# A change to a kernel

A Trainium2 kernel in Tile for eight cores. Each change is traced through the code before it is run; then its result is given, and at the end why.

## The inputs

From the reference program:

~~~python
kernel_name = 'mk_adaln_d1_jaxref_r8_56bee1'
~~~

The reference program's inputs, by name, type and shape, before any split over the cores:

~~~text
L0_attn_x: bfloat16 [1, 2048, 256]
L0_attn_q_w: bfloat16 [256, 256]
L0_attn_k_w: bfloat16 [256, 256]
L0_attn_v_w: bfloat16 [256, 256]
L0_attn_g_w: bfloat16 [256, 256]
L0_attn_out_w: bfloat16 [256, 256]
L0_attn_fc1_w: bfloat16 [256, 1024]
L0_attn_fc1_b: bfloat16 [1024]
L0_attn_fc2_w: bfloat16 [1024, 256]
L0_attn_fc2_b: bfloat16 [256]
L0_attn_retn_norm_w: bfloat16 [256]
L0_attn_final_norm_w: bfloat16 [256]
L0_ffn_gate_w: bfloat16 [16, 256]
L0_ffn_expert_gate_up: bfloat16 [16, 352, 256]
L0_ffn_expert_down: bfloat16 [16, 256, 176]
L0_ffn_shared_gate_up: bfloat16 [1408, 256]
L0_ffn_shared_down: bfloat16 [256, 704]
L0_ffn_shared_gate_vec: bfloat16 [1, 256]
L0_c: bfloat16 [1, 256]
L0_wmod: bfloat16 [256, 1536]
~~~

## The kernel

This version passes the check below.

~~~python
import contextlib
import numpy as np
import ml_dtypes
import concourse.bass as bass
import concourse.tile as tile
from concourse import mybir
AF = mybir.ActivationFunctionType
ALU = mybir.AluOpType
AX = mybir.AxisListType
BF = mybir.dt.bfloat16
F32 = mybir.dt.float32
ALL8 = ("core_a", "core_b", "hbm")
GROUPS = [list(range(8))]
H, DH, T, EPS = 16, 16, 256, 1e-5
def input_shard_spec():
    return {
        "L0_attn_x": (None, ALL8, None),
        "L0_ffn_expert_gate_up": (ALL8, None, None),
        "L0_ffn_expert_down": (ALL8, None, None),
        "L0_ffn_shared_down": (None, ALL8),
    }
def _constants():
    bf = ml_dtypes.bfloat16
    gam = 1.0 - 2.0 ** (-5.0 - np.arange(H, dtype=np.float64))
    angle = 1.0 / 10000.0 ** np.linspace(0.0, 1.0, DH // 2)
    angle = np.concatenate([angle, angle])
    pos = np.arange(2048, dtype=np.float64)
    cos = np.cos(pos[:, None] * angle)
    sin = np.sin(pos[:, None] * angle)
    sgn = np.where(np.arange(DH) < DH // 2, -1.0, 1.0)
    loc = pos % T
    vdec = 0.25 * gam[None, :] ** (-loc[:, None])
    s = (1.0 - gam[None, :] ** (pos[:, None] + 1)) / (1.0 - gam[None, :])
    invf2 = s * gam[None, :] ** (-2.0 * loc[:, None]) / 16.0
    def shard(t):
        return np.ascontiguousarray(t.reshape(8, 2, 128, 32).transpose(0, 2, 1, 3).reshape(8, 128, 64))
    tab = shard(np.concatenate([vdec, invf2], axis=1)).astype(np.float32)
    cs = shard(np.concatenate([cos, sin * sgn], axis=1)).astype(bf).view(np.float32)
    ws = np.zeros((8, 128, 256))
    for r in range(8):
        for rp in range(r):
            for h in range(H):
                for d in range(DH):
                    ws[r, rp * 16 + d, (h // 8) * 128 + (h % 8) * 16 + d] = gam[h] ** (T * (r - rp))
    mine = np.concatenate([tab, cs, np.ascontiguousarray(ws.astype(bf)).view(np.float32)], axis=2)
    ident = np.eye(128)
    causal = (np.arange(128)[None, :] >= np.arange(128)[:, None]).astype(np.float64)
    bd = np.zeros((128, 136))
    for h in range(8):
        bd[h * 16:(h + 1) * 16, h * 17:(h + 1) * 17] = 1.0
    common = np.ascontiguousarray(np.concatenate([ident, causal, bd], axis=1).astype(bf)).view(np.float32)
    qm = np.zeros((128, 2), np.float32)
    par = (np.arange(128) // 16) % 2
    qm[:, 0] = par == 0
    qm[:, 1] = par == 1
    common = np.concatenate([common, qm], axis=1)
    return (np.ascontiguousarray(mine), np.ascontiguousarray(common))
def kernel(tc, ins, outs):
    with tc.manual_schedule():
        _body(tc, ins, outs)
def _body(tc, ins, outs):
    nc = tc.nc
    out = outs[0]
    mine_np, common_np = _constants()
    mine_d = nc.inline_tensor(mine_np, name="c_mine")
    common_d = nc.inline_tensor(common_np, name="c_common")
    def I(n):
        return ins[n]
    def row(n):
        return I(n).rearrange("(a n) -> a n", a=1)
    with tc.sbuf_pool(name="w", bufs=1) as P, tc.sbuf_pool(name="t2", bufs=2) as P2, \
            tc.sbuf_pool(name="t8", bufs=16) as P8, tc.tile_pool(name="dr", bufs=1, space=bass.MemoryType.DRAM) as PD, \
            tc.psum_pool(name="ptp", bufs=2) as PT, tc.psum_pool(name="pmm", bufs=4) as PM, \
            tc.psum_pool(name="pacc", bufs=2) as PA, contextlib.ExitStack() as stack:
        def psT(shape, name, dt=BF):
            return PT.tile(shape, dt, name=name, tag="tp")
        def psM(shape, name):
            return PM.tile(shape, F32, name=name, tag="mm")
        def psA(shape, name):
            return PA.tile(shape, F32, name=name, tag="acc")
        def load(eng, dst, src):
            return eng.dma_start(out=dst, in_=src)
        TT, TS, STT = nc.vector.tensor_tensor, nc.vector.tensor_scalar, nc.vector.scalar_tensor_tensor
        ACT = nc.scalar.activation
        MM = nc.tensor.matmul
        PLT = nc.gpsimd.tensor_tensor
        I32 = mybir.dt.int32
        R2 = range(2)
        def after(b, a):
            tc.add_manual_dep(b.ins, a.ins.name, mybir.DependencyInfo(mybir.DependencyClass.NoSync, mybir.DependencyReason.DATA),
                              reason="order")
        wz = P.tile([128, 512], BF, name="wz")
        nc.vector.memset(wz[:], 0.0)
        ones = P.tile([128, 128], BF, name="ones")
        nc.vector.memset(ones[:], 1.0)
        rows = P.tile([1, 768], BF, name="rows")
        x = P.tile([128, 2, 256], BF, name="x")
        for i in R2:
            load(nc.sync if i == 0 else nc.scalar, x[:, i, :], I("L0_attn_x")[0, i * 128:(i + 1) * 128, :])
        pid = nc.sync.partition_id()
        load(nc.gpsimd, rows[0:1, 0:256], I("L0_c")[:, :])
        load(nc.gpsimd, rows[0:1, 256:512], row("L0_attn_retn_norm_w"))
        load(nc.gpsimd, rows[0:1, 512:768], row("L0_attn_final_norm_w"))
        wmod = P.tile([128, 2, 1536], BF, name="wmod")
        wm = I("L0_wmod").rearrange("(k p) n -> p k n", p=128)
        common = P.tile([128, 198], F32, name="common")
        load(nc.scalar, common[:, 0:64], common_d[:, 0:64])
        load(nc.sync, wmod[:, :, 0:512], wm[:, :, 0:512])
        nc.scalar.preload_act_table(AF.Silu)
        cb16 = common[:, 0:196].bitcast(BF)
        ident, causal, bdm = cb16[:, 0:128], cb16[:, 128:256], cb16[:, 256:392]
        qm = common[:, 196:198]
        w4 = P.tile([128, 2, 1024], BF, name="w4")
        for n, nm in enumerate(["q", "k", "v", "g"]):
            if n == 2:
                cm = P.tile([128, 224], F32, name="cm")
                load(nc.sync, cm[:], mine_d[bass.ds(pid, 1)].rearrange("a p c -> (a p) c"))
                load(nc.sync, common[:, 64:198], common_d[:, 64:198])
            load(nc.sync, w4[:, :, n * 256:(n + 1) * 256], I("L0_attn_%s_w" % nm).rearrange("(k p) n -> p k n", p=128))
        tab = cm[:, 0:64].rearrange("p (i c) -> p i c", i=2)
        cs = cm[:, 64:96].bitcast(BF).rearrange("p (i c) -> p i c", i=2)
        ws = cm[:, 96:224].bitcast(BF)
        egu = I("L0_ffn_expert_gate_up").rearrange("e (g f) h -> (e g) f h", g=2)
        guA = P.tile([128, 4, 256], BF, name="guA")
        load(nc.sync, guA[:], egu[:, 0:128, :].rearrange("q f h -> f q h"))
        guB = P.tile([96, 2, 256], BF, name="guB")
        for e in R2:
            load(nc.sync, guB[48 * e:48 * e + 48], egu[2 * e:2 * e + 2, 128:176, :].rearrange("g f h -> f g h"))
        shg = P.tile([88, 2, 256], BF, name="shg")
        load(nc.sync, shg[:], I("L0_ffn_shared_gate_up").rearrange("(g f) h -> f g h", g=2)[bass.ds(pid * 88, 88)])
        load(nc.sync, wmod[:, :, 512:1536], wm[:, :, 512:1536])
        wout = P.tile([128, 2, 256], BF, name="wout")
        load(nc.sync, wout[:], I("L0_attn_out_w").rearrange("(k p) n -> p k n", p=128))
        fc1 = P.tile([128, 2, 1024], BF, name="fc1")
        fc2 = P.tile([128, 8, 256], BF, name="fc2")
        dn = P.tile([128, 4, 176], BF, name="dn")
        shd = P.tile([128, 2, 88], BF, name="shd")
        b1r = P.tile([128, 1024], BF, name="b1r")
        nc.gpsimd.memset(b1r[:], 0.0)
        b2r = P.tile([1, 256], BF, name="b2r")
        gw = P.tile([17, 256], BF, name="gw")
        def late_loads():
            load(nc.gpsimd, b1r[0:1], row("L0_attn_fc1_b"))
            load(nc.sync, shd[:], I("L0_ffn_shared_down").rearrange("(b p) i -> p b i", p=128))
            load(nc.sync, b2r[:], row("L0_attn_fc2_b"))
            load(nc.sync, gw[0:16], I("L0_ffn_gate_w")[:, :])
            load(nc.sync, dn[:], I("L0_ffn_expert_down").rearrange("e (b p) i -> p (e b) i", p=128))
            load(nc.sync, gw[16:17], I("L0_ffn_shared_gate_vec")[:, :])
        mhalf = P.tile([128, 2], F32, name="mhalf")
        nc.vector.memset(mhalf[:], -0.5)
        onef = P.tile([128, 1], F32, name="onef")
        nc.vector.memset(onef[:], 1.0)
        tiny = P.tile([128, 1], F32, name="tiny")
        nc.vector.memset(tiny[:], 1e-30)
        x1s = P.tile([128, 256], F32, name="x1s")
        root = 16.0 * np.sqrt(EPS)
        hi = float(np.float32(ml_dtypes.bfloat16(root)))
        epss = [P.tile([1, 1], BF, name="eps%d" % j) for j in R2]
        nc.vector.memset(epss[0][:], hi)
        nc.vector.memset(epss[1][:], float(root - hi))
        r8 = P.tile([128, 2, 8], F32, name="r8")
        nc.vector.memset(r8[:], -3.0e38)
        mine2 = P.tile([96, 2, 256], BF, name="mine2")
        nc.vector.memset(mine2[64:96, 1, :], 0.0)
        mine = P.tile([128, 4, 448], BF, name="mine")
        nc.vector.memset(mine[:, :, 440:448], 0.0)
        dummy = psM([128, 512], "dummy")
        for j in range(7):
            MM(dummy[:], lhsT=wz[:, 0:128], rhs=wz[:], start=True, stop=True)
        sall = P.tile([128, 272], BF, name="sall")
        wall = P.tile([128, 8, 4, 448], BF, name="wall")
        dall = P.tile([128, 8, 512], BF, name="dall")
        rall = P.tile([128, 6, 512], BF, name="rall")
        every = [P.tile([128, 8, 256], BF, name="every")]
        ev1 = P.tile([128, 8, 256], BF, name="ev")
        cc = stack.enter_context(tc.collective(
            replica_groups=GROUPS, shared_outs=[sall[:], wall[:], dall[:], rall[:], every[0][:], ev1[:]], sems=8))
        def transpose2(p, src):
            for k in R2:
                nc.tensor.transpose(p[:, k, :], src[:, k * 128:(k + 1) * 128], ident)
        PC = nc.vector.tensor_copy
        mv = P.tile([128, 2, 2], F32, name="mv1")
        sts = [P2.tile([128, 6], F32, name="l1st") for i in R2]
        ves = [P2.tile([128, 1], F32, name="ve1") for i in R2]
        rs1 = P.tile([128, 2], F32, name="rs1")
        for i in R2:
            nc.vector.bn_stats(sts[i][:], x[:, i, :])
            nc.vector.bn_aggr(mv[:, i, :], sts[i][:])
            TS(ves[i][:], mv[:, i, 1:2], EPS, None, op0=ALU.add)
            PLT(rs1[:, i:i + 1], ves[i][:], mhalf[:, 0:1], op=ALU.pow)
        late_loads()
        pcb = psM([128, 2], "pcb")
        for k in R2:
            MM(pcb[:, k:k + 1], lhsT=rows[:, k * 128:(k + 1) * 128], rhs=ones[0:1, 0:1], start=(k == 0), stop=(k == 1), skip_group_check=True)
        scc = P.tile([128, 2], BF, name="scc")
        ACT(scc[:], pcb[:], AF.Silu)
        scb = P.tile([128, 2, 128], BF, name="scb")
        nc.scalar.copy(scb[:], scc[:].unsqueeze(2).to_broadcast([128, 2, 128]))
        mc = P.tile([128, 8], F32, name="mc")
        def column(c, ps=psM):
            pn = ps([128, 2], "wcol")
            for n in R2:
                MM(pn[:, n:n + 1], lhsT=rows[:, 256 * c + n * 128:256 * c + n * 128 + 128], rhs=ones[0:1, 0:1], start=(n == 0),
                   stop=(n == 1), skip_group_check=True)
            PC(mc[:, 2 + 2 * c:4 + 2 * c], pn[:])
        column(1)
        dummy = psM([128, 512], "dummy")
        MM(dummy[:, 0:256], lhsT=wz[:, 0:128], rhs=wz[:, 0:256], start=True, stop=True)
        xh = P.tile([128, 2, 256], BF, name="xh")
        def norm1(i):
            TS(xh[:, i, :], x[:, i, :], mv[:, i, 0:1], rs1[:, i:i + 1], op0=ALU.subtract, op1=ALU.mult)
        norm1(0)
        pc = psM([128, 4], "modc")
        for n in range(4):
            for k in R2:
                MM(pc[:, n:n + 1], lhsT=wmod[:, k, n * 128:(n + 1) * 128], rhs=scc[:, k:k + 1],
                   start=(n == 0 and k == 0), stop=(n == 3 and k == 1), skip_group_check=True)
        xts = []
        ab = P.tile([128, 4], F32, name="ab")
        am = P.tile([128, 4], F32, name="am")
        for i in R2:
            p = psT([128, 2, 128], "xhT")
            if i == 1:
                STT(ab[:, 0:2], pc[:, 2:4], 1.0, mc[:, 4:6], op0=ALU.add, op1=ALU.mult)
                TT(ab[:, 2:4], pc[:, 0:2], mc[:, 4:6], op=ALU.mult)
                ACT(am[:, 0:2], pc[:, 2:4], AF.Identity, bias=onef[:])
                nc.scalar.copy(am[:, 2:4], pc[:, 0:2])
                norm1(1)
            transpose2(p, xh[:, i, :])
            xts.append(p)
            if i == 0:
                MM(dummy[:], lhsT=wz[:, 0:128], rhs=wz[:], start=True, stop=True)
        hT = P.tile([128, 2, 2, 128], BF, name="hT")
        qkb = P.tile([128, 2, 32, 2, 8], BF, name="qkb")
        qk = P.tile([128, 2, 512], BF, name="qk")
        vv = P.tile([128, 2, 16, 17], BF, name="vv")
        sg = P.tile([128, 2, 256], BF, name="sg")
        rst = P.tile([128, 2], F32, name="rst")
        rsq = P.tile([128, 2], F32, name="rsq")
        ss1 = P.tile([128, 2], F32, name="ss1")
        invf = P.tile([128, 2, 16], F32, name="invf")
        pqk, pvg = [], []
        hmT = P.tile([128, 2, 2, 128], BF, name="hmT")
        for i in R2:
            for k in R2:
                TS(hT[:, i, k, :], xts[i][:, k, :], ab[:, k:k + 1], ab[:, 2 + k:3 + k], op0=ALU.mult, op1=ALU.add)
        for k in R2:
            ACT(hmT[:, 0, k, :], xts[0][:, k, :], AF.Identity, bias=am[:, 2 + k:3 + k], scale=am[:, k:k + 1])
        for k in R2:
            TS(hmT[:, 1, k, :], xts[1][:, k, :], am[:, k:k + 1], am[:, 2 + k:3 + k], op0=ALU.mult, op1=ALU.add)
        sqs = []
        for i in R2:
            sq = P2.tile([128, 2, 128], BF, name="sqT")
            TT(sq[:], hmT[:, i], hmT[:, i], op=ALU.mult)
            sqs.append(sq)
        for i in R2:
            pq = psA([128, 512], "pqk")
            for k in R2:
                MM(pq[:], lhsT=hT[:, i, k, :], rhs=w4[:, k, 0:512], start=(k == 0), stop=(k == 1))
            pqk.append(pq)
        def wide(k, g, pt=None):
            pt = psT([128, 448], "wT") if pt is None else pt
            for e in R2:
                nc.tensor.transpose(pt[:, e * 128:(e + 1) * 128], guA[:, 2 * e + g, k * 128:(k + 1) * 128], ident)
            nc.tensor.transpose(pt[:, 256:352], guB[:, g, k * 128:(k + 1) * 128], ident[0:96, 0:96])
            nc.tensor.transpose(pt[:, 352:440], shg[:, g, k * 128:(k + 1) * 128], ident[0:88, 0:88])
            return pt
        def wide_out(k, g, pt, cp=nc.scalar.copy):
            cp(mine[:, k * 2 + g, 0:440], pt[:, 0:440])
        def project_vg(i):
            pv = psM([128, 512], "pvg")
            for k in R2:
                MM(pv[:], lhsT=hT[:, i, k, :], rhs=w4[:, k, 512:1024], start=(k == 0), stop=(k == 1))
            pvg.append(pv)
        project_vg(0)
        pss = psT([128, 2], "pss", F32)
        for i in R2:
            for k in R2:
                MM(pss[:, i:i + 1], lhsT=sqs[i][:, k, :], rhs=ones[:, 0:1], start=(i == 0 and k == 0), stop=(i == 1 and k == 1),
                   skip_group_check=True)
        project_vg(1)
        w00 = wide(0, 0)
        def evac_qk(i):
            nc.scalar.copy(qkb[:, i], pqk[i][:].rearrange("p (h j a) -> p h a j", h=32, a=2))
        def rms1():
            TS(ss1[:], pss[:], 1.0 / 256.0, EPS, op0=ALU.mult, op1=ALU.add)
        def rotary(i):
            q4 = qkb[:, i]
            m1 = P2.tile([128, 32, 16], BF, name="m1")
            m2 = P2.tile([128, 32, 2, 8], BF, name="m2")
            (TT if i == 0 else PLT)(m1[:], q4.rearrange("p h a j -> p h (a j)"), cs[:, i, 0:16].unsqueeze(1).to_broadcast([128, 32, 16]), op=ALU.mult)
            yield
            for par in R2:
                TT(m2[:, :, par, :], q4[:, :, 1 - par, :],
                   cs[:, i, 16 + par * 8:24 + par * 8].unsqueeze(1).to_broadcast([128, 32, 8]), op=ALU.mult)
            yield
            TT(qk[:, i, :], m1[:].rearrange("p h d -> p (h d)"), m2[:].rearrange("p h a j -> p (h a j)"), op=ALU.add)
            yield
            TT(vv[:, i, :, 0:16], pvg[i][:, 0:256].rearrange("p (h d) -> p h d", d=16),
               vdr[:, i].unsqueeze(2).to_broadcast([128, 16, 16]), op=ALU.mult)
            yield
        def silu_g(i):
            ACT(sg[:, i, :], pvg[i][:, 256:512], AF.Silu, scale=rst[:, i:i + 1])
        evac_qk(0)
        evac_qk(1)
        wide_out(0, 0, w00)
        rot = [rotary(0), rotary(1)]
        next(rot[0])
        next(rot[1])
        next(rot[0])
        rms1()
        PLT(rst[:], ss1[:], mhalf[:], op=ALU.pow)
        PLT(vv[:, :, :, 16], tab[:, :, 0:16], rst[:].unsqueeze(2).to_broadcast([128, 2, 16]), op=ALU.mult)
        PLT(invf[:], tab[:, :, 16:32], ss1[:].unsqueeze(2).to_broadcast([128, 2, 16]), op=ALU.mult)
        next(rot[0])
        nc.vector.reciprocal(rsq[:], ss1[:])
        next(rot[1])
        vdr = P.tile([128, 2, 16], F32, name="vdr")
        TT(vdr[:], tab[:, :, 0:16], rsq[:].unsqueeze(2).to_broadcast([128, 2, 16]), op=ALU.mult)
        column(2, psA)
        next(rot[0])
        next(rot[1])
        next(rot[1])
        def send_wall(k):
            inc = cc.remote_dma_broadcast_einops(wall[:, :, 2 * k:2 * k + 2].rearrange("p r a f -> p r (a f)"),
                                                 mine[:, 2 * k:2 * k + 2].rearrange("p a f -> p (a f)"),
                                                 remote_sem=cc.sems[1 + k], repeat="R p f -> S p R f")
            cc.wait_inc(cc.sems[1 + k], inc, acquire=[wall[:, :, 2 * k:2 * k + 2]])
        pSf = psA([128, 512], "pS")
        pS = pSf[0:16, 0:272].rearrange("p (h c) -> p h c", c=17)
        def warm_into(t, n):
            for j in range(n):
                MM(t[:], lhsT=wz[:, 0:128], rhs=wz[:], start=True, stop=True)
        qeos = [P2.tile([128, 2, 2, 128], BF, name="qeo") for i in R2]
        kTs = [P2.tile([128, 2, 128], BF, name="kT") for i in R2]
        As = [P2.tile([128, 4, 2, 2, 128], BF, name="A") for i in R2]
        po = [None, None]
        def state(i):
            for h in range(16):
                MM(pS[:, h, :], lhsT=qk[:, i, 256 + h * 16:272 + h * 16], rhs=vv[:, i, h, :],
                   start=(i == 0 and h == 0), stop=(i == 1 and h == 15), skip_group_check=True)
        def qkT(i):
            pt = psT([128, 4, 128], "qkT")
            for b in range(4):
                nc.tensor.transpose(pt[:, b, :], qk[:, i, b * 128:(b + 1) * 128], ident)
            return pt
        def score_mm(i, pr_):
            psc = psM([128, 2, 2, 128], "psc")
            for hf in R2:
                MM(psc[:, hf], lhsT=kTs[i][32 * pr_:32 * pr_ + 32, hf, :], rhs=qeos[i][32 * pr_:32 * pr_ + 32, hf, :, :],
                   start=(hf == 0), stop=(hf == 1), tile_position=(32 * pr_, 0), skip_group_check=True)
            return psc
        def score(i, pr_, eng):
            mask(i, pr_, eng, score_mm(i, pr_))
        def mask(i, pr_, eng, psc):
            A = As[i]
            if eng == "v":
                TT(A[:, pr_].rearrange("p a b c -> p (a b) c"), psc[:].rearrange("p a b c -> p (a b) c"),
                   causal.unsqueeze(1).to_broadcast([128, 4, 128]), op=ALU.mult)
            else:
                araw = P2.tile([128, 4, 128], BF, name="araw")
                nc.scalar.copy(araw[:], psc[:].rearrange("p a b c -> p (a b) c"))
                nc.gpsimd.affine_select(A[:, pr_].rearrange("p a b c -> p (a b) c"), araw[:], pattern=[[0, 4], [1, 128]],
                                        compare_op=ALU.is_ge, fill=0.0, base=0, channel_multiplier=-1)
        po0f = []
        def new_po(i, n=0):
            t = psA([128, 512], "po")
            warm_into(t, n)
            po0f.append(t)
            po[i] = t[:, 0:272].rearrange("p (h c) -> p h c", c=17)
        def av(i, pr_):
            if po[i] is None:
                new_po(i)
            for hf in R2:
                for par in R2:
                    h = hf * 8 + pr_ * 2 + par
                    MM(po[i][:, h, :], lhsT=As[i][:, pr_, hf, par, :], rhs=vv[:, i, h, :], start=(pr_ == 0 and hf == 0 and par == 0),
                       stop=False, skip_group_check=True)
        def carry(i, st, last):
            for hf in R2:
                dst = po[i][:, hf * 8:hf * 8 + 8, :].rearrange("p h c -> p (h c)")
                for par in R2:
                    MM(dst, lhsT=qeos[i][:, hf, par, :], rhs=st[:, hf, :], start=False, stop=last and hf == 1 and par == 1,
                       skip_group_check=True)
        def warm(n, ps=None):
            d = psT([128, 512], "warm", F32) if ps is None else ps([128, 512], "warm")
            for j in range(n):
                MM(d[:], lhsT=wz[:, 0:128], rhs=wz[:], start=True, stop=True)
        TSQ = lambda i, a, pt: TS(qeos[i][:, :, a, :], pt[:, 0:2, :], qm[:, a:a + 1], None, op0=ALU.mult)
        ASQ = lambda i, a, pt: ACT(qeos[i][:, :, a, :], pt[:, 0:2, :], AF.Copy, scale=qm[:, a:a + 1])
        pt0 = qkT(0)
        nc.scalar.copy(kTs[0][:], pt0[:, 2:4, :])
        ASQ(0, 0, pt0)
        ASQ(0, 1, pt0)
        warm_into(pSf, 4)
        silu_g(0)
        silu_g(1)
        state(0)
        state(1)
        smine = P.tile([16, 272], BF, name="smine")
        nc.scalar.copy(smine[:], pSf[0:16, 0:272])
        p00 = score_mm(0, 0)
        p01 = score_mm(0, 1)
        p02 = score_mm(0, 2)
        pt1 = qkT(1)
        nc.scalar.copy(kTs[1][:], pt1[:, 2:4, :])
        p03 = score_mm(0, 3)
        bd0 = P.tile([128, 2, 136], BF, name="bd0")
        pb = psA([128, 2, 136], "pbd0")
        for hf in R2:
            MM(pb[:, hf, :], lhsT=qk[:, 0, 256 + hf * 128:384 + hf * 128],
               rhs=vv[:, 0, hf * 8:hf * 8 + 8, :].rearrange("p h c -> p (h c)"), start=(hf == 0), stop=(hf == 1), skip_group_check=True)
        mask(0, 0, "v", p00)
        inc = cc.remote_dma_broadcast_einops(sall[:], smine[:], remote_sem=cc.sems[0], repeat="R p f -> S (R p) f")
        cc.wait_inc(cc.sems[0], inc, acquire=[sall[:]])
        nc.gpsimd.memset(fc1[:, 0, 0:1], 0.0)
        load(nc.sync, fc1[:], I("L0_attn_fc1_w").rearrange("(k p) n -> p k n", p=128))
        load(nc.sync, fc2[:], I("L0_attn_fc2_w").rearrange("(k p) n -> p k n", p=128))
        mask(0, 1, "a", p01)
        mask(0, 2, "v", p02)
        new_po(0, 3)
        mask(0, 3, "v", p03)
        TT(bd0[:], pb[:], bdm.unsqueeze(1).to_broadcast([128, 2, 136]), op=ALU.mult)
        ASQ(1, 0, pt1)
        ASQ(1, 1, pt1)
        wide_out(0, 1, wide(0, 1))
        bds = P.tile([128, 2, 136], BF, name="bds")
        pbs = psT([128, 2, 136], "pbds", F32)
        for hf in R2:
            MM(pbs[:, hf, :], lhsT=ws[:, hf * 128:(hf + 1) * 128], rhs=sall[:, hf * 136:(hf + 1) * 136], start=(hf == 0), stop=(hf == 1),
               skip_group_check=True)
        for pr_ in (0, 2, 1):
            av(0, pr_)
        score(1, 0, "a")
        send_wall(0)
        TT(bds[:], pbs[:], bdm.unsqueeze(1).to_broadcast([128, 2, 136]), op=ALU.mult)
        p11 = score_mm(1, 1)
        mask(1, 1, "v", p11)
        p12 = score_mm(1, 2)
        mask(1, 2, "v", p12)
        score(1, 3, "a")
        av(0, 3)
        carry(0, bds, True)
        pc2 = psT([128, 6], "modc2", F32)
        for n, blk in enumerate([6, 7, 8, 9, 10, 11]):
            for k in R2:
                MM(pc2[:, n:n + 1], lhsT=wmod[:, k, blk * 128:(blk + 1) * 128], rhs=scb[:, k, 0:1],
                   start=(n == 0 and k == 0), stop=(n == 5 and k == 1), skip_group_check=True)
        mc2 = P.tile([128, 6], F32, name="mc2")
        new_po(1, 1)
        for pr_ in (0, 1, 2, 3):
            av(1, pr_)
        carry(1, bd0, False)
        carry(1, bds, True)
        ab2 = P.tile([128, 2], F32, name="ab2")
        gbc = P.tile([128, 2], F32, name="gbc")
        sgn = P.tile([128, 2], F32, name="sgn")
        def gates():
            TS(ab2[:], mc2[:, 2:4], 1.0, None, op0=ALU.add)
            yield
            TS(sgn[:], mc2[:, 4:6], 0.0, 2.0, op0=ALU.is_ge, op1=ALU.mult)
            yield
            STT(gbc[:], mc2[:, 4:6], -1.0, mc2[:, 4:6], op0=ALU.mult, op1=ALU.max)
            yield
            TS(sgn[:], sgn[:], 1.0, None, op0=ALU.subtract)
            yield
            STT(gbc[:], gbc[:], 0.25, sgn[:], op0=ALU.max, op1=ALU.mult)
            yield
        osg = P.tile([128, 2, 256], BF, name="osg")
        ys = [P2.tile([128, 256], BF, name="y") for i in R2]
        yT = P.tile([128, 2, 2, 128], BF, name="yT")
        def norm(i):
            o3 = osg[:, i, :].rearrange("p (h d) -> p h d", d=16)
            sq = P2.tile([128, 16, 17], F32, name="sq")
            ACT(sq[:], po[i][:], AF.Square, scale=0.25)
            nc.scalar.copy(o3, po[i][:, :, 0:16])
            yield
            PLT(osg[:, i, :], osg[:, i, :], sg[:, i, :], op=ALU.mult)
            yield
            a = P2.tile([128, 16], F32, name="na")
            nc.vector.tensor_reduce(a[:], sq[:, :, 0:16], axis=AX.X, op=ALU.add)
            den = P2.tile([128, 16], F32, name="nden")
            TT(den[:], sq[:, :, 16], invf[:, i, :], op=ALU.max)
            yield
            STT(a[:], den[:], 16.0 * EPS, a[:], op0=ALU.mult, op1=ALU.add)
            yield
            y = P2.tile([128, 16], F32, name="ny")
            t = P2.tile([128, 16], F32, name="nt")
            u = P2.tile([128, 16], F32, name="nu")
            TS(y[:].bitcast(I32), a[:].bitcast(I32), -0.5, 1597463007.0, op0=ALU.mult, op1=ALU.add)
            oy = P2.tile([128, 16, 16], F32, name="noy")
            PLT(oy[:], o3, y[:].unsqueeze(2).to_broadcast([128, 16, 16]), op=ALU.mult)
            yield
            TT(t[:], y[:], y[:], op=ALU.mult)
            yield
            TT(u[:], t[:], a[:], op=ALU.mult)
            yield
            TS(t[:], u[:], 0.375, -1.25, op0=ALU.mult, op1=ALU.add)
            yield
            TT(t[:], t[:], u[:], op=ALU.mult)
            yield
            STT(ys[i][:].rearrange("p (h d) -> p h d", d=16), t[:].unsqueeze(2).to_broadcast([128, 16, 16]), 1.875, oy[:],
                op0=ALU.add, op1=ALU.mult)
            yield
        pf = [[None, None], [None, None]]
        def bias1(i):
            for hf in R2:
                pf[i][hf] = psM([128, 4, 128], "pf1")
                for f4 in range(4):
                    f = hf * 4 + f4
                    MM(pf[i][hf][:, f4, :], lhsT=b1r[:, f * 128:(f + 1) * 128], rhs=ones[:], start=(f4 == 0), stop=False,
                       skip_group_check=True)
        dns = P.tile([128, 4, 128], BF, name="dns")
        dnr = P.tile([128, 2, 2, 48], BF, name="dnr")
        shs = P.tile([128, 2, 88], BF, name="shs")
        def scale_dn(b):
            d4 = dn[:].rearrange("p (e b) j -> p e b j", e=2)[:, :, b, :]
            nc.gpsimd.tensor_scalar(dns[:].rearrange("p (e b) j -> p e b j", e=2)[:, :, b, :], d4[:, :, 0:128], gbc[:, b:b + 1],
                                    None, op0=ALU.mult)
            yield
            ACT(dnr[:, b], d4[:, :, 128:176], AF.Copy, scale=gbc[:, b:b + 1])
            ACT(shs[:, b, :], shd[:, b, :], AF.Copy, scale=gbc[:, b:b + 1])
            yield
        sd0, sd1 = scale_dn(0), scale_dn(1)
        n0, n1 = norm(0), norm(1)
        pxs, xn, base = [], [], [None, None]
        rs3 = P.tile([128, 2], F32, name="rs3")
        gar = P.tile([128, 256], F32, name="gar")
        grb = P.tile([128, 256], BF, name="grb")
        b2g = P.tile([1, 256], BF, name="b2g")
        grr = P.tile([128, 4, 12, 128], BF, name="grr")
        dmine = P.tile([128, 512], BF, name="dmine")
        def spill(q):
            nc.gpsimd.tensor_copy(grr[:, q].rearrange("p t (r c) -> p t r c", c=16),
                                  wall[:, :, q, 256:448].rearrange("p r (t c) -> p t r c", c=16))
        def basis(i):
            base[i] = P2.tile([128, 256], F32, name="base")
            op_ = PLT if i == 0 else TT
            op_(base[i][:], (x1s[:] if i == 0 else pxs[1][:, 0:256]), gar[:], op=ALU.mult)
            yield
            op_(base[i][:], base[i][:], x[:, i, :], op=ALU.add)
            yield
        def down_T():
            pt = psT([128, 4, 128], "wT")
            for q in range(4):
                nc.tensor.transpose(pt[:, q, :], dns[:, q, :], ident)
            nc.scalar.copy(dmine[:], pt[:].rearrange("p q c -> p (q c)"))
            pt = psT([96, 2, 2, 128], "wT")
            for b in R2:
                nc.tensor.transpose(pt[:, 0, b, :], dnr[:, b].rearrange("p e j -> p (e j)"), ident)
                nc.tensor.transpose(pt[0:88, 1, b, :], shs[:, b, :], ident)
            PC(mine2[:, 0, :], pt[:, 0].rearrange("p b c -> p (b c)"))
            PC(mine2[0:88, 1, :], pt[0:88, 1].rearrange("p b c -> p (b c)"))
        def send_down():
            i1 = cc.remote_dma_broadcast_einops(dall[:], dmine[:], remote_sem=cc.sems[3], repeat="R p f -> S p R f")
            cc.wait_inc(cc.sems[3], i1, acquire=[dall[:]])
            i2 = cc.remote_dma_broadcast_einops(rall[:], mine2[:].rearrange("p a c -> p (a c)"), remote_sem=cc.sems[4],
                                                repeat="R (j p) f -> S (R p) j f", sizes={"p": 16})
            cc.wait_inc(cc.sems[4], i2, acquire=[rall[:]])
        def attn_out(i):
            px = psA([128, 257], "px")
            for k in R2:
                MM(px[:, k * 128:(k + 1) * 128], lhsT=hmT[:, i, k, :], rhs=ident, start=(k == 0), stop=False, skip_group_check=True)
            for e in epss:
                MM(px[:, 256:257], lhsT=ones[0:1], rhs=e[:], start=False, stop=False, skip_group_check=True)
            pxs.append(px)
            yield
            pt = psT([128, 2, 128], "yT")
            transpose2(pt, ys[i])
            PC(yT[:, i], pt[:])
            yield
            for k in R2:
                MM(px[:, 0:256], lhsT=yT[:, i, k, :], rhs=wout[:, k, :], start=False, stop=(k == 1), skip_group_check=True)
            yield
        def resid(i):
            junk = P2.tile([128, 257], BF, name="junk")
            ss = P2.tile([128, 1], F32, name="ss3")
            ACT(junk[:], pxs[i][:], AF.Square, scale=1.0 / 16.0, accum_out=ss[:])
            if i == 0:
                nc.scalar.copy(x1s[:], pxs[0][:, 0:256])
            yield
            PLT(rs3[:, i:i + 1], ss[:], mhalf[:, 0:1], op=ALU.pow)
            yield
        def rms3(i):
            n = P2.tile([128, 256], BF, name="xn")
            if i == 0:
                TS(n[:], pxs[0][:, 0:256], rs3[:, i:i + 1], None, op0=ALU.mult)
            else:
                ACT(n[:], pxs[i][:, 0:256], AF.Copy, scale=rs3[:, i:i + 1])
            xn.append(n)
        fc2g = P.tile([128, 8, 256], BF, name="fc2g")
        def fold2(f):
            TT(fc2g[:, f:f + 2, :], fc2[:, f:f + 2, :], grb[:].unsqueeze(1).to_broadcast([128, 2, 256]), op=ALU.mult)
        xnT = P.tile([128, 2, 2, 128], BF, name="xnT")
        def xnTp(i):
            if i == 0:
                pts = [psT([128, 128], "xnT") for k in R2]
                for k in R2:
                    nc.tensor.transpose(pts[k][:], xn[0][:, k * 128:(k + 1) * 128], ident)
                TS(xnT[:, 0, 0, :], pts[0][:], mc[:, 6:7], None, op0=ALU.mult)
                TS(xnT[:, 0, 1, :], pts[1][:], mc[:, 7:8], None, op0=ALU.mult)
                return
            pt = PM.tile([128, 2, 128], BF, name="xnT", tag="mm")
            transpose2(pt, xn[i])
            for k in R2:
                ACT(xnT[:, i, k, :], pt[:, k, :], AF.Copy, scale=mc[:, 6 + k:7 + k])
        ge = P.tile([128, 2, 8, 128], BF, name="ge")
        p2s = []
        def ffn1(i, hfs=R2, act=True):
            for hf in hfs:
                for f4 in range(4):
                    f = hf * 4 + f4
                    for k in R2:
                        MM(pf[i][hf][:, f4, :], lhsT=fc1[:, k, f * 128:(f + 1) * 128], rhs=xnT[:, i, k, :],
                           start=False, stop=(f4 == 3 and k == 1), skip_group_check=True)
                if act:
                    ACT(ge[:, i, hf * 4:hf * 4 + 4, :], pf[i][hf][:], AF.Gelu_apprx_tanh)
        def ffn2(i, hfs=R2):
            if 0 in hfs:
                p2s.append(psA([128, 256], "p2"))
            p2 = p2s[i]
            for hf in hfs:
                for f in range(4 * hf, 4 * hf + 4):
                    MM(p2[:], lhsT=ge[:, i, f, :], rhs=fc2g[:, f, :], start=(f == 0), stop=(f == 7))
                if hf == 0:
                    MM(p2[:], lhsT=ones[0:1], rhs=b2g[:], start=False, stop=False)
        xo = P.tile([128, 2, 256], F32, name="xo")
        xh2 = P.tile([128, 2, 256], BF, name="xh2")
        h2T = P.tile([128, 2, 2, 128], BF, name="h2T")
        mv2 = P.tile([128, 2, 2], F32, name="mv2")
        rs2 = P.tile([128, 2], F32, name="rs2")
        def ln2(i):
            TT(xo[:, i, :], p2s[i][:], base[i][:], op=ALU.add)
            yield
            st = P2.tile([128, 6], F32, name="l2st")
            nc.vector.bn_stats(st[:], xo[:, i, :])
            yield
            nc.vector.bn_aggr(mv2[:, i, :], st[:])
            yield
            ve2 = P2.tile([128, 1], F32, name="ve2")
            TS(ve2[:], mv2[:, i, 1:2], EPS, None, op0=ALU.add)
            PLT(rs2[:, i:i + 1], ve2[:], mhalf[:, 0:1], op=ALU.pow)
            yield
            TS(xh2[:, i, :], xo[:, i, :], mv2[:, i, 0:1], rs2[:, i:i + 1], op0=ALU.subtract, op1=ALU.mult)
            yield
        def x2T(i):
            if i == 0:
                pts = [psT([128, 128], "x2T") for k in R2]
                for k in R2:
                    nc.tensor.transpose(pts[k][:], xh2[:, 0, k * 128:(k + 1) * 128], ident)
                TS(h2T[:, 0, 0, :], pts[0][:], ab2[:, 0:1], mc2[:, 0:1], op0=ALU.mult, op1=ALU.add)
                ACT(h2T[:, 0, 1, :], pts[1][:], AF.Identity, bias=mc2[:, 1:2], scale=ab2[:, 1:2])
                return
            pt = psT([128, 2, 128], "x2T")
            transpose2(pt, xh2[:, i, :])
            for k in R2:
                yield
                ACT(h2T[:, i, k, :], pt[:, k, :], AF.Identity, bias=mc2[:, k:k + 1], scale=ab2[:, k:k + 1])
            yield
        lgp = [None, None]
        def logits(i):
            lgp[i] = psA([128, 17], "lg")
            for k in R2:
                MM(lgp[i][:], lhsT=h2T[:, i, k, :], rhs=gT[:, k, :], start=(k == 0), stop=(k == 1))
        next(n0)
        next(n0)
        next(n1)
        g_ = gates()
        started = []
        for _ in range(3):
            next(n0)
            if not started:
                PC(mc2[:], pc2[:])
                started.append(1)
            next(g_)
        next(n1)
        a0, a1 = attn_out(0), attn_out(1)
        next(a0)
        for g in R2:
            wide_out(1, g, wide(1, g))
        for _ in n0:
            next(g_, None)
        next(n1)
        pg = psM([128, 512], "modg")
        warm_into(pg, 1)
        for k in R2:
            MM(pg[:, 0:256], lhsT=scb[:, k, :], rhs=wmod[:, k, 512:768], start=(k == 0), stop=(k == 1))
        gsg = P.tile([128, 256], F32, name="gsg")
        ACT(gsg[:], pg[:, 0:256], AF.Sign, bias=tiny[:])
        gab = P.tile([128, 256], F32, name="gab")
        next(sd0)
        send_wall(1)
        next(a0)
        next(a0)
        pt = psT([128, 2, 18], "gT")
        for k in R2:
            nc.tensor.transpose(pt[:, k, 0:17], gw[:, k * 128:(k + 1) * 128], ident[0:17, 0:17])
        gT = P.tile([128, 2, 17], BF, name="gT")
        bias1(0)
        next(n1)
        next(a1)
        bias1(1)
        q0, q1 = resid(0), resid(1)
        next(q0)
        next(q0)
        ACT(gab[:], pg[:, 0:256], AF.Abs)
        nc.scalar.copy(gT[:], pt[:, :, 0:17])
        for _ in range(5):
            next(n1)
        rms3(0)
        STT(gar[:], gab[:], 0.25, gsg[:], op0=ALU.max, op1=ALU.mult)
        for _ in n1:
            pass
        nc.scalar.copy(grb[:], gar[:])
        next(sd0)
        next(sd1)
        nc.scalar.preload_act_table(AF.Gelu_apprx_tanh)
        for _ in basis(0):
            pass
        xnTp(0)
        TT(b2g[:], b2r[:], gar[0:1, :], op=ALU.mult)
        fold2(0)
        next(a1)
        ffn1(0)
        next(a1)
        fold2(2)
        fold2(4)
        fold2(6)
        next(q1)
        next(q1)
        next(sd1)
        ffn2(0)
        l0, l1 = ln2(0), ln2(1)
        rms3(1)
        xnTp(1)
        next(l0)
        next(l0)
        next(l0)
        next(l0)
        down_T()
        send_down()
        for q in range(4):
            spill(q)
        ffn1(1, (0,))
        next(l0)
        b1_ = basis(1)
        next(b1_)
        ffn1(1, (1,), False)
        for _ in x2T(0):
            pass
        ACT(ge[:, 1, 4:8, :], pf[1][1][:], AF.Gelu_apprx_tanh)
        next(b1_)
        logits(0)
        nc.scalar.preload_act_table(AF.Silu)
        fin = P.tile([128, 2, 256], BF, name="fin")
        cwb = P.tile([128, 2, 19, 128], BF, name="cwb")
        cwd = [PD.tile([17, 128], BF, name="cwd%d" % i) for i in R2]
        cwTs = [P2.tile([17, 128], BF, name="cwT") for i in R2]
        groups = [("f", r) for r in range(0, 8, 2)] + [("r", 0), ("r", 3), ("s", 0), ("s", 3)]
        def route(i):
            lgs = P2.tile([128, 17], F32, name="lgs")
            PC(lgs[:], lgp[i][:])
            yield
            t8 = P2.tile([128, 8], F32, name="t8")
            nc.vector.max(t8[:], lgs[:, 0:16])
            zz = P2.tile([128, 17], F32, name="zz")
            PC(zz[:, 16:17], lgs[:, 16:17])
            yield
            TS(zz[:, 0:16], lgs[:, 0:16], t8[:, 0:1], None, op0=ALU.subtract)
            th = P2.tile([128, 17], F32, name="th")
            ACT(th[:], zz[:], AF.Tanh, scale=0.5)
            PC(r8[:, i, 0:4], t8[:, 0:4])
            yield
            mr = P2.tile([128, 16], F32, name="mr")
            nc.vector.match_replace(mr[:], r8[:, i, :], lgs[:, 0:16], 3.0e38)
            yield
            om = P2.tile([128, 16], F32, name="om")
            TS(om[:], th[:, 0:16], -1.0, 1.0, op0=ALU.mult, op1=ALU.add)
            msk = P2.tile([128, 16], F32, name="msk")
            TS(msk[:], mr[:], 2.9e38, None, op0=ALU.is_ge)
            yield
            nc.vector.reciprocal(om[:], om[:])
            cw = P2.tile([128, 17], BF, name="cw")
            TS(cw[:, 16:17], th[:, 16:17], 0.5, 0.5, op0=ALU.mult, op1=ALU.add)
            yield
            STT(om[:], th[:, 0:16], 1.0, om[:], op0=ALU.add, op1=ALU.mult)
            yield
            dl = P2.tile([128, 16], F32, name="dl")
            s4 = P2.tile([128, 1], F32, name="s4")
            nc.vector.tensor_tensor_reduce(dl[:], om[:], msk[:], op0=ALU.mult, op1=ALU.add, scale=1.0, scalar=0.0, accum_out=s4[:])
            yield
            nc.vector.reciprocal(s4[:], s4[:])
            yield
            TS(cw[:, 0:16], dl[:], s4[:], None, op0=ALU.mult)
            yield cw
        def spread_T(i, cw):
            pt = psT([17, 128], "cwT")
            nc.tensor.transpose(pt[:], cw[:], ident)
            return pt
        def spread(i, pt):
            nc.scalar.copy(cwTs[i][:], pt[:])
            eng = nc.sync
            eng.dma_start(out=cwd[i][:, :], in_=cwTs[i][:])
            flat = cwd[i][:, :].rearrange("e t -> (e t)")
            for a, b in ((0, 8), (8, 17)):
                eng.dma_start(out=cwb[:, i, a:b, :].rearrange("p e t -> p (e t)"),
                              in_=flat[a * 128:b * 128].unsqueeze(0).to_broadcast([128, (b - a) * 128]))
            eng.dma_start(out=cwb[:, i, 17:19, :].rearrange("p e t -> p (e t)"),
                          in_=flat[0:2048].rearrange("(r c) -> r c", r=8).unsqueeze(1).to_broadcast([8, 16, 256]))
        hhs, sus, accs, cnts = {}, {}, {}, [[0, 0], [0, 0]]
        def gate_up(n_):
            i, (kind, a) = n_ // 8, groups[n_ % 8]
            n = 4 if kind == "f" else 3
            pgu = [psM([128, 4, 128], "pg%d" % g) for g in R2]
            for g in R2:
                for t in range(n):
                    for k in R2:
                        if kind == "f":
                            l = wall[:, a + t // 2, k * 2 + g, (t % 2) * 128:(t % 2) * 128 + 128]
                        else:
                            l = grr[:, k * 2 + g, (0 if kind == "r" else 6) + a + t, :]
                        MM(pgu[g][:, t, :], lhsT=l, rhs=h2T[:, i, k, :], start=(t == 0 and k == 0),
                           stop=(t == n - 1 and k == 1), skip_group_check=True)
            yield
            sl = P2.tile([128, 4, 128], BF, name="sl")
            ACT(sl[:, 0:n], pgu[0][:, 0:n], AF.Silu)
            yield
            su = P8.tile([128, 4, 128], BF, name="su")
            TT(su[:, 0:n], sl[:, 0:n], pgu[1][:, 0:n], op=ALU.mult)
            sus[n_] = su
            yield
        def weigh(n_, eng=nc.vector):
            i, (kind, a) = n_ // 8, groups[n_ % 8]
            n = 4 if kind == "f" else 3
            hh = sus[n_]
            if kind == "f":
                c = cwb[:, i, 2 * a:2 * a + 4, :]
            else:
                ci = 16 if kind == "s" else (17 if a == 0 else 18)
                c = cwb[:, i, ci:ci + 1, :].to_broadcast([128, 3, 128])
            eng.tensor_tensor(hh[:, 0:n], sus[n_][:, 0:n], c, op=ALU.mult)
            hhs[n_] = hh
        def down(n_, cols=(0, 1)):
            i, (kind, a) = n_ // 8, groups[n_ % 8]
            if i not in accs:
                accs[i] = [psA([128, 128], "macc%d" % c) if c == 0 else PT.tile([128, 128], F32, name="macc1", tag="tp") for c in R2]
            n = 4 if kind == "f" else 3
            for c in cols:
                for t in range(n):
                    if kind == "f":
                        o = (t % 2) * 256 + c * 128
                        w = dall[:, a + t // 2, o:o + 128]
                    else:
                        o = (0 if kind == "r" else 256) + c * 128
                        w = rall[:, a + t, o:o + 128]
                    MM(accs[i][c][:], lhsT=hhs[n_][:, t, :], rhs=w, start=(cnts[i][c] == 0), stop=(cnts[i][c] == 27))
                    cnts[i][c] += 1
        def finish(i, cols=(0, 1)):
            for c in cols:
                TT(fin[:, i, c * 128:c * 128 + 128], accs[i][c][:], xo[:, i, c * 128:c * 128 + 128], op=ALU.add)
            sl_ = slice(cols[0] * 128, cols[-1] * 128 + 128)
            dst = (every[0] if i == 0 else ev1)[:, :, sl_]
            sem = cc.sems[5 + i + cols[0]]
            inc = cc.remote_dma_broadcast_einops(dst, fin[:, i, sl_], remote_sem=sem, repeat="R p f -> S p R f")
            cc.wait_inc(sem, inc, acquire=[dst])
            if cols[-1] == 1:
                nc.sync.dma_start(out=out[0].rearrange("(r i p) h -> i p r h", p=128, i=2)[i], in_=(every[0] if i == 0 else ev1)[:])
        rt = [route(0), route(1)]
        cws = [None, None]
        def steps(i, n):
            for _ in range(n):
                v = next(rt[i], None)
                cws[i] = v if v is not None else cws[i]
        gu = [gate_up(n_) for n_ in range(16)]
        def go(*a):
            for n_ in a:
                next(gu[n_], None)
        go(0)
        steps(0, 5)
        go(1)
        ffn2(1)
        go(0)
        steps(0, 2)
        go(1)
        steps(0, 3)
        go(0)
        pcw = spread_T(0, cws[0])
        spread(0, pcw)
        go(2)
        go(1)
        next(l1)
        go(2)
        next(l1)
        go(3)
        next(l1)
        next(l1)
        go(2)
        go(3)
        next(l1)
        go(4)
        go(4)
        go(3, 4)
        xt1 = x2T(1)
        next(xt1)
        go(5)
        next(xt1)
        go(5)
        next(xt1)
        go(6)
        logits(1)
        go(5, 6)
        steps(1, 2)
        go(7, 7)
        steps(1, 1)
        go(6)
        dq = 0
        def downs(n):
            global_dq = dq
            for k in range(global_dq, global_dq + n):
                down(k)
                if k == 7:
                    finish(0)
            return global_dq + n
        go(8)
        steps(1, 1)
        weigh(0)
        steps(1, 1)
        go(7)
        go(8)
        steps(1, 2)
        weigh(1)
        steps(1, 1)
        dq = downs(1)
        go(8)
        steps(1, 1)
        go(9)
        dq = downs(1)
        steps(1, 1)
        go(9)
        weigh(2)
        weigh(3)
        go(9)
        go(10)
        pcw = spread_T(1, cws[1])
        spread(1, pcw)
        dq = downs(1)
        go(10)
        weigh(4)
        go(10)
        dq = downs(2)
        go(11, 11)
        weigh(5)
        weigh(6)
        go(11)
        dq = downs(1)
        go(12, 12)
        weigh(7)
        go(12)
        dq = downs(2)
        go(13, 13)
        weigh(8)
        weigh(9)
        weigh(10, nc.gpsimd)
        weigh(12, nc.gpsimd)
        go(13)
        weigh(13, nc.gpsimd)
        dq = downs(2)
        go(14, 14)
        go(14)
        weigh(11)
        dq = downs(1)
        go(15, 15)
        weigh(14)
        go(15)
        weigh(15)
        while dq < 13:
            down(dq)
            dq += 1
        for c in R2:
            for k in range(13, 16):
                down(k, (c,))
            finish(1, (c,))
~~~

## The check

Each version is built for the chip and then run in the instruction-level simulator with its race detector on. The run must end, and the outputs must be finite and agree with the reference within bounds. A version can fail by a data race, a semaphore race, a deadlock, NaN or inf, wrong values, a read of memory that it has not written, or a refusal by the build. The simulator fills memory that was never written with NaN and refuses most reads of bytes that still belong to an earlier tile. Tile gives a tile its slot at its first write; tiles of one tag take their slots in the order in which the code first writes them, while other ready work may be reordered; a deadlock over slots is found when the kernel is built.

## Change 1, to the kernel above

~~~diff
--- before.py
+++ after.py
@@ -565,7 +565,7 @@
                 MM(px[:, 256:257], lhsT=ones[0:1], rhs=e[:], start=False, stop=False, skip_group_check=True)
             pxs.append(px)
             yield
-            pt = psT([128, 2, 128], "yT")
+            pt = PM.tile([128, 2, 128], BF, name="yT", tag="mm") if i == 0 else psT([128, 2, 128], "yT")
             transpose2(pt, ys[i])
             PC(yT[:, i], pt[:])
             yield
@@ -666,13 +666,11 @@
         next(n0)
         next(n1)
         g_ = gates()
-        started = []
-        for _ in range(3):
-            next(n0)
-            if not started:
-                PC(mc2[:], pc2[:])
-                started.append(1)
-            next(g_)
+        next(n0)
+        next(n0)
+        PC(mc2[:], pc2[:])
+        next(n0)
+        next(g_)
         next(n1)
         a0, a1 = attn_out(0), attn_out(1)
         next(a0)
@@ -681,16 +679,16 @@
         for _ in n0:
             next(g_, None)
         next(n1)
+        next(a0)
         pg = psM([128, 512], "modg")
-        warm_into(pg, 1)
         for k in R2:
             MM(pg[:, 0:256], lhsT=scb[:, k, :], rhs=wmod[:, k, 512:768], start=(k == 0), stop=(k == 1))
         gsg = P.tile([128, 256], F32, name="gsg")
         ACT(gsg[:], pg[:, 0:256], AF.Sign, bias=tiny[:])
         gab = P.tile([128, 256], F32, name="gab")
+        ACT(gab[:], pg[:, 0:256], AF.Abs)
         next(sd0)
         send_wall(1)
-        next(a0)
         next(a0)
         pt = psT([128, 2, 18], "gT")
         for k in R2:
@@ -703,21 +701,18 @@
         q0, q1 = resid(0), resid(1)
         next(q0)
         next(q0)
-        ACT(gab[:], pg[:, 0:256], AF.Abs)
+        next(n1)
+        next(n1)
+        STT(gar[:], gab[:], 0.25, gsg[:], op0=ALU.max, op1=ALU.mult)
+        nc.scalar.copy(grb[:], gar[:])
+        nc.scalar.preload_act_table(AF.Gelu_apprx_tanh)
         nc.scalar.copy(gT[:], pt[:, :, 0:17])
-        for _ in range(5):
-            next(n1)
         rms3(0)
-        STT(gar[:], gab[:], 0.25, gsg[:], op0=ALU.max, op1=ALU.mult)
-        for _ in n1:
-            pass
-        nc.scalar.copy(grb[:], gar[:])
-        next(sd0)
-        next(sd1)
-        nc.scalar.preload_act_table(AF.Gelu_apprx_tanh)
         for _ in basis(0):
             pass
         xnTp(0)
+        for _ in n1:
+            pass
         TT(b2g[:], b2r[:], gar[0:1, :], op=ALU.mult)
         fold2(0)
         next(a1)
@@ -726,6 +721,8 @@
         fold2(2)
         fold2(4)
         fold2(6)
+        next(sd0)
+        next(sd1)
         next(q1)
         next(q1)
         next(sd1)
~~~

### Trace

1. The diff, hunk by hunk.
- `attn_out`: the "yT" PSUM tile for i == 0 moves from tag "tp" (2 slots) to tag "mm" (4 slots), BF, [128, 2, 128]. For i == 1 it stays on "tp".
- The `started` loop is unrolled. `PC(mc2[:], pc2[:])` now follows two `next(n0)`, and only one `next(g_)` remains there, not three.
- The second `next(a0)` moves ahead of `pg`, `warm_into(pg, 1)` goes, and the Abs into `gab` moves up behind Sign.
- After `resid(0)`: two `next(n1)` instead of five; `gar`, `grb` and the Gelu preload move up; the rest of `n1` moves behind `xnTp(0)`; the second `next(sd0)` and first `next(sd1)` leave.
- Those two `next` calls reappear behind `fold2(6)`.

2. Does `norm(0)` still finish before its result is used? `norm` has 10 yields, and the tenth follows `ys[i]`. `n0` gets 2 calls at the top, then 3, which makes 5. `for _ in n0` runs yields 6 to 10 and writes `ys[0]`. The moved `next(a0)` follows that loop and runs `transpose2(pt, ys[0])`, so the writer precedes the read.

3. Do the gates still run to the end with fewer early calls? `gates` has 5 yields: `ab2`, `sgn`, `gbc`, `sgn`, `gbc`. One call comes after `PC(mc2[:], pc2[:])`, so `mc2` is written before `TS(ab2[:], mc2[:, 2:4], ...)`. The five trips of `for _ in n0` then run steps 2, 3, 4 and 5, and the fifth trip returns the default. `gbc` is final before `next(sd0)` reads `gbc[:, 0:1]`.

4. Does the later read of `pc2` hold a "tp" slot too long? The next "tp" tile is `wide(1, 0)`, written after `next(a0)` and so after `PC(mc2...)` in the code. The copy waits only on PE work already issued and on DVE work for `n0`, whose inputs are `po[0]`, `invf` and `a`. None of it depends on `wide(1, 0)`, so no cycle forms.

5. Tag "mm" with the new tile. Order of first writes: score(1,0), p11, p12, score(1,3), yT0, pg, pf00, pf01, pf10, pf11, then xnT for i = 1. With four slots, take it that each tile follows the one four places before.
- yT0 follows score(1,0), read by the ACT copy into `araw`; pg follows p11, read by `mask(1, 1, "v", p11)`.
- pf00 follows p12 and pf01 follows score(1,3), both masked earlier.
- pf10 follows yT0, whose reader is `PC(yT[:, i], pt[:])`, written before `bias1(1)`.
- pf11 follows pg, whose readers are Sign and now Abs, both before `bias1(1)` in the code.
- xnT follows pf00, read by the Gelu of `ffn1(0)`.
Every releasing read stands earlier than the write that needs its slot, so a cycle over "mm" is not found.

6. Is yT0 legal in that bank, and does it leave accumulation bits that harm pf10? It takes 512 bytes per partition, under one 2 KiB bank, and a BF tile on tag "mm" is also what `xnTp(1)` makes. The Trainium skill's page "PSUM — Partial Sum Buffer" states that a transpose of 2-byte elements overwrites and never accumulates; runs of 128 elements are even and aligned. pf10 opens with `start=(f4 == 0)`, which clears the bits of its bank, and its f4 = 1, 2, 3 then overwrite. Stale yT0 data cannot be added.

7. Tag "tp" without yT0: wide(1,0), wide(1,1), gT, xnT0, xnT1, yT1, and the two of `down_T`. gT follows wide(1,0) and xnT0 follows wide(1,1), both copied by `wide_out`. xnT1 needs gT's slot, freed by `nc.scalar.copy(gT[:], ...)`, which stands before `xnTp(0)`. On ACT that copy is now behind the `grb` copy, which waits for `gar` on DVE, which waits for Abs and Sign. DVE's two `n1` steps before `gar` need only Pool and DVE results. yT1 follows xnT0, read by DVE in `xnTp(0)`. `down_T`'s pair follows xnT1 and yT1. The chain always points backwards.

8. What did the removed warm-up matmul cover? It wrote `pg[:, 0:512]`. The remaining matmuls write `pg[:, 0:256]`, k == 0 with start. Sign and Abs read only `pg[:, 0:256]`, so no unwritten PSUM is read.

9. `n1` count: 1 at the top, 2 before `attn_out`, 3 after the `n0` loop, 4 after `bias1(0)`, then two calls to 6. Yield 5 made `y` and `oy`, yield 6 `t`. `for _ in n1` after `xnTp(0)` runs 7 to 10 and writes `ys[1]`. The reader is `next(a1)` number two, after `fold2(0)`. Number one, before `bias1(1)`, writes only `px`. Could px1 lack a slot? It takes po[0]'s or po[1]'s, read by Square and the copy in yield 1 of each norm.

10. `gar` and its users: Sign fills `gsg`, Abs fills `gab`, then the STT makes `gar`, then the `grb` copy. `basis(0)` reads `x1s` (written in `resid(0)`) and `gar`; `b2g` and `fold2` come afterwards. All writers precede.

11. `scale_dn`: `sd0` first step early, its second and `sd1`'s first behind `fold2(6)`, `sd1`'s second after `resid(1)`. All four precede `down_T`, so `dns`, `dnr` and `shs` are full. Their ACT work is Copy, which the ScalarE LUT page counts among the cheap functions in every set, so the Gelu preload does not spoil it. The same page notes that loads are placed before each activation that needs one, which covers Square in `resid(1)`.

12. Do the sends change? `send_wall(1)` still follows both `wide_out(1, g)` and the first `next(sd0)`; semaphore indices, counts and the order of sends stay the same.

13. Weighing: the riskiest new access is yT0 sharing an "mm" bank with pf10, closed by `PC(yT[:, i], pt[:])` standing before `bias1(1)` and by pf10's `start=(f4 == 0)`. The generator counts and slot chains all close, so the forecast is a run that ends with the same values.

Verdict before the run: it passes the check (chance of passing: 92 in 100).

### Result

The version passed the check.

## Why change 1 passed

A near version deadlocked:

~~~text
concourse.bass_interp.DeadlockException: Deadlock detected!
Tile yT_667 (needed by I-668, InstMatmult from kernel.py::180) is waiting for a slot of tag 'mm' of pool 'pmm' (bufs=4); all of that tag's slots are held by pf1_608, pf1_613, pf1_624, pf1_629.
If the tiles on a line above must be live at the same time, raise bufs= for their tag or give some of them another tag.
Core 0, ins I-669, InstMatmult from kernel.py::180 deadlocked waiting for instruction I-668, InstMatmult from kernel.py::180 to start in instruction I-669
Core 0, ins I-670, InstTensorCopy from kernel.py::570 deadlocked waiting for instruction I-669, InstMatmult from kernel.py::180 to complete in instruction I-670
[cut]
~~~

From that version to this one:

~~~diff
--- before.py
+++ after.py
@@ -566,5 +566,5 @@
             pxs.append(px)
             yield
-            pt = PM.tile([128, 2, 128], BF, name="yT", tag="mm")
+            pt = PM.tile([128, 2, 128], BF, name="yT", tag="mm") if i == 0 else psT([128, 2, 128], "yT")
             transpose2(pt, ys[i])
             PC(yT[:, i], pt[:])
~~~

The change moves only the first "yT" tile to tag 'mm', and the easiest place to break is the second. Its transpose is issued at the `next(a1)` after `fold2(0)`, straight before `ffn1(0)`. By then `bias1(0)` and `bias1(1)` have put the four "pf1" tiles into all four 'mm' slots. A "pf1" slot becomes free only after the Gelu in `ffn1(0)`, and that Gelu needs matmuls queued on TensorE behind the transpose.

The near version used 'mm' for both. Its message shows that wait: `yT_667` needs a slot of 'mm' while pf1_608, pf1_613, pf1_624 and pf1_629 hold all four. I-669 then waits for I-668.

Here `if i == 0 else psT([128, 2, 128], "yT")` sends the second tile to tag 'tp'. There it follows the first "xnT" tile, whose reader, the `TS` in `xnTp(0)`, is already issued. The first "yT" is safe on 'mm': it follows the `score(1, 0, "a")` tile, read by the copy into `araw`, and its own reader `PC(yT[:, i], pt[:])` is issued before `bias1(1)` reuses the slot. The deciding rule, that a tile waits until a slot of its tag is released, comes from the message and the code.

The trace in hindsight. The forecast was right. Step 7 decided it, with "yT1 follows xnT0, read by DVE"; step 5 closed the 'mm' side, and its eleven-tile order recounts correctly. Step 13 ranked yT0 and pf10 as the riskiest pair, while the near run broke on the second "yT". Step 4 is false in a detail: "whose inputs are po[0], invf and a" should read `sq`, `invf`, `den` and `a`, since only ScalarE reads `po[0]`; the conclusion stands. The generator counts (10 yields of `norm`, 5 of `gates`) hold. The result settles the slot doubts; a run on a chip is not run.

To carry over. When a PSUM tile moves to another tag, list for each call which tiles hold that tag's slots when it is first written, and check that at least one slot is free or comes free without work that waits for that write, such as TensorE work queued behind it.
